# A change to a kernel

A Trainium2 kernel in raw Bass. Each change is traced through the code before it is run; then its result is given, and at the end why.

## The inputs

From the reference program:

~~~python
kernel_name = 'mk_xattn_seq_d4_seqx_r4_e2b37e'
~~~

The reference program's inputs, by name, type and shape:

~~~text
x: float32 [2, 1024, 256]
ctx_1024: float32 [2, 77, 256]
itok_BxS_0_255: int32 [2, 1024]
mask_Bx1x1xS2_if1: int32 [2, 1, 1, 77]
L0_xattn_w_qkv: float32 [256, 768]
L0_xattn_b_qkv: float32 [768]
L0_xattn_w_ckv: float32 [256, 512]
L0_xattn_b_ckv: float32 [512]
L0_xattn_g1: float32 [256]
L0_xattn_be1: float32 [256]
L0_xattn_g2: float32 [256]
L0_xattn_be2: float32 [256]
L0_xattn_gf: float32 [256]
L0_xattn_bf: float32 [256]
L0_xattn_w1: float32 [256, 1024]
L0_xattn_b1: float32 [1024]
L0_xattn_w2: float32 [1024, 256]
L0_xattn_b2: float32 [256]
L1_xattn_Wq: float32 [3, 256, 256]
L1_xattn_bq: float32 [3, 256]
L1_xattn_Wk: float32 [3, 256, 256]
L1_xattn_bk: float32 [3, 256]
L1_xattn_Wv: float32 [3, 256, 256]
L1_xattn_bv: float32 [3, 256]
L1_xattn_gamma: float32 [3, 256]
L1_xattn_beta: float32 [3, 256]
L1_xattn_Wff: float32 [3, 256, 256]
L1_xattn_bff: float32 [3, 256]
L2_xattn_gamma_q: float32 [256]
L2_xattn_gamma_kv: float32 [256]
L2_xattn_Wq: float32 [256, 256]
L2_xattn_Wk: float32 [256, 256]
L2_xattn_Wv: float32 [256, 256]
L2_xattn_Wo: float32 [256, 256]
L3_xattn_wv: float32 [16, 16]
L3_xattn_wk: float32 [16, 16]
L3_xattn_wq: float32 [16, 16]
L3_xattn_w_out: float32 [256, 256]
L3_xattn_b_out: float32 [256]
L3_xattn_g1: float32 [256]
L3_xattn_beta1: float32 [256]
L3_xattn_w_ff1: float32 [256, 1024]
L3_xattn_b_ff1: float32 [1024]
L3_xattn_w_ff2: float32 [1024, 256]
L3_xattn_b_ff2: float32 [256]
L3_xattn_g2: float32 [256]
L3_xattn_beta2: float32 [256]
~~~

## The kernel

This version passes the check below. Parts that the changes do not touch are left out, as marked.

~~~python
from contextlib import ExitStack
import concourse.bass as bass
from concourse import mybir
F32 = mybir.dt.float32
F32R = mybir.dt.float32r
BF16 = mybir.dt.bfloat16
I32 = mybir.dt.int32
ALU = mybir.AluOpType
ACT = mybir.ActivationFunctionType
AX = mybir.AxisListType
ds = bass.ds
B, T, D, F, SC = 2, 1024, 256, 1024, 77
P = 128
TOK = B * T
NT = TOK // P
TB = T // P
CH = 512
# ... lines 18 to 22 left out
COLS = {"L0q": 0, "L0k": 2, "L0c": 4, "L0f": 6, "L1q": 14, "L1k": 20, "L3f": 26, "g1": 34, "be1": 36,
# ... lines 24 to 34 left out
class LoadSems:
    def __init__(self, s):
        (self.x, self.w0, self.w1a, self.w1b, self.w1c, self.w2, self.w3, self.ctx, self.masks, self.cleared,
         self.out) = s[0:11]
        self.x_chunks = s[11:15]
class NormSems:
    def __init__(self, s):
        self.step, self.var_ready, self.std_ready, self.scale_ready, self.normed, self.weighted, self.finished = s
class TurnSems:
    def __init__(self, s):
        self.turned, self.taken = s
class SquareSems:
    def __init__(self, s):
        self.product2, self.taken2 = s
class FeedForwardSems:
    def __init__(self, s):
        self.hid_product, self.hid_ready, self.hid_high, self.hid_split, self.hid_used, self.added, \
            self.x_high, self.x_split = s
class SplitSems:
    def __init__(self, s):
# ... lines 55 to 62 stand in the diff
         self.max_ready, self.max_split, self.cleared, self.summed, self.denominated, self.tile_summed,
         self.denominators_copied, self.first_rows) = s[0:15]
        self.loaded = s[15:22]
        self.rows_sent = s[22:25]
        self.triangle = s[25]
class WindowSems:
    def __init__(self, s):
        (self.ctx_moments, self.ctx_rooted, self.ctx_scaled, self.ctx_turned, self.ctx_taken, self.kv_product,
         self.kv_copied, self.kv_split, self.moments, self.rooted, self.scaled, self.turned, self.taken, self.q_product,
         self.q_taken, self.k_gathered, self.k_used, self.v_gathered, self.v_taken, self.weighed, self.summed,
         self.o_turned, self.o_taken, self.o_product, self.added) = s
class QuerySems:
    def __init__(self, s):
        (self.x_turned, self.x_taken, self.product, self.rounded, self.taken, self.split, self.v_product, self.v_taken,
         self.v_stored) = s
class HotSems:
    def __init__(self, s):
        self.squared, = s
class ContextSems:
    def __init__(self, s):
        self.key_product, self.keys_ready, self.value_product, self.values_ready, self.zeros_found = s
class LayerSems:
    def __init__(self, s):
        (self.turned, self.taken, self.f_product, self.f_taken, self.split, self.v_product, self.v_taken,
         self.v_ready, self.encoded, self.keyed, self.diagonal, self.scored, self.centred, self.raised, self.summed,
         self.weighed, self.p_turned, self.p_taken, self.valued, self.added) = s[0:20]
        self.stored, self.v_stored = s[20:24], s[24:28]
class FeatureItem:
    def __init__(self, mms, n, func, bias, reverse, dst):
        self.mms, self.n, self.func, self.bias, self.reverse, self.dst = mms, n, func, bias, reverse, dst
class ValueItem:
    def __init__(self, mms, p, row, g, dst):
        self.mms, self.p, self.row, self.g, self.dst = mms, p, row, g, dst
class KeyTile:
    def __init__(self, c, kind, j, diag, q0, first, last, index):
        self.c, self.kind, self.j, self.diag, self.q0 = c, kind, j, diag, q0
        self.first, self.last, self.index = first, last, index
class Attention:
    def __init__(self, dh, n, ctx, self_keys, causal, window, scale, masked, query_mask):
        self.dh, self.n, self.ctx, self.self, self.causal = dh, n, ctx, self_keys, causal
        self.window, self.scale, self.masked, self.query_mask = window, scale, masked, query_mask
class LayerItems:
    def __init__(self, features, values):
        self.features, self.values = features, values
class Weights:
    def __init__(self, qkv=None, ckv=None, w1=None, w2=None, out=None, bd=None):
        self.qkv, self.ckv, self.w1, self.w2, self.out, self.bd = qkv, ckv, w1, w2, out, bd
# ... lines 110 to 112 left out
def program(nc, ctx, a, out):
    def sb(name, shape, dt=F32):
        return ctx.enter_context(nc.sbuf_tensor(name, shape, dt))
    def lasting(prefix, n):
        return [ctx.enter_context(nc.semaphore(f"{prefix}_{i}")) for i in range(n)]
    sets = [[ctx.enter_context(nc.semaphore(f"set{r}_{i}")) for i in range(SEMAPHORES)] for r in range(3)]
    taken = {}
    def sems(stage, kind, count):
        n = taken.get(stage, 0)
        taken[stage] = n + count
        assert taken[stage] <= SEMAPHORES
        return kind(sets[stage % 3][n:n + count])
# ... lines 125 to 127 left out
    Y = sb("y_tok", [P, NT * D])
    XT = sb("x_feat", [P, NT * D])
    WA = sb("w_even", [P, 6656])
    WB = sb("w_odd", [P, 4096])
    RA = sb("rows_even", [P, len(ROWS_L3) + 1, D])
    RB = sb("rows_odd", [P, len(ROWS_L1), D])
    STK = sb("stacks", [P, 2, 8192], F32R)
    VS = sb("v_group", [P, 2, 1152])
    OT = sb("o_feat", [P, CH])
    OD = sb("o_denom", [64, CH])
    SCR = sb("scratch", [P, CH])
    MB = sb("mask_rows", [P, TOK], BF16)
    COL = sb("cols", [P, NCOLS])
# ... lines 141 to 147 left out
    CAUSAL_SCR = [SCR[:, :], MB[:, CH:3 * CH].bitcast(F32)]
    ONES = sb("ones", [P, 32])
    ONES_ROW = sb("ones_row", [1, P])
# ... lines 151 to 155 left out
    NB = sb("minus_mean_rstd", [P, NT])
# ... lines 157 to 164 left out
    KB = sb("key_bias", [P, NT])
# ... lines 166 to 171 left out
    PS = ctx.enter_context(nc.psum_tensor("banks", [P, 8, CH], F32))
# ... lines 173 to 176 left out
    PB = XT[:, :].rearrange("p (s r h n) -> p s r h n", s=2, r=2, h=2)
# ... lines 178 to 193 left out
    def need(e, sem, value):
        if not (isinstance(value, int) and value <= 0):
            e.wait_ge(sem, value)
# ... lines 197 to 265 left out
    def ln(stage):
        return sems(stage, NormSems, 7)
# ... lines 268 to 271 left out
    def ln_steps(e, s, src, mode, eps, add=None, weighted=None, arrived=None):
# ... lines 273 to 310 left out
    def ln_vector(e, s, src, mode, eps, add=None, weighted=None, arrived=None):
# ... lines 312 to 330 left out
    def normalise(e, s, c, src, dst, mode):
        e.wait_ge(s.scale_ready, c + 1)
        for t in range(4 * c, 4 * c + 4):
            z = e.activation(dst[:, t, :], src[:, t, :], ACT.Identity, scale=RS[:, t:t + 1],
                             bias=0.0 if mode == "rms" else NB[:, t:t + 1])
        z.then_inc(s.normed, 1)
    def ln_scalar(e, s, src, dst, mode, tn=None, cols=None):
        for c in range(NC + 2):
# ... lines 339 to 342 left out
            if tn is not None and c > 1:
                take_turned(e, tn, c - 2, cols)
    def turn_chunk(e, s, c, src, ready=None):
        if ready is not None:
# ... lines 347 to 353 left out
    def take_turned(e, s, c, cols=None):
        for k in range(KT):
            n = 2 * c + k
            scale, bias = cols or (None, None)
            e.wait_ge(s.turned, n + 1)
            e.activation(XTF[:, k, c * CH:(c + 1) * CH], PS[:, 4 + n % 4, :], ACT.Identity,
                         scale=1.0 if scale is None else COL[:, scale + k:scale + k + 1],
                         bias=0.0 if bias is None else COL[:, bias + k:bias + k + 1]).then_inc(s.taken, 1)
    def turn_tensor(e, s, src, ready=None):
# ... lines 363 to 367 left out
    def turn_square_tensor(e, tn, sq, w, src, ready=None):
# ... lines 369 to 376 left out
    def turn_ctx_tensor(e, s, src, ready=None, value=1):
        if ready is not None:
# ... lines 379 to 382 left out
                            ID[0:SC, 0:SC]).then_inc(s.turned, 1)
    def turn_ctx_scalar(e, s):
        e.wait_ge(s.turned, B * KT)
        e.activation(CTXT[:, :, :].rearrange("p k (b n) -> p k b n", b=B),
# ... lines 387 to 399 stand in the diff
            assert len(feat) == len(vals)
            for it, v in zip(feat, vals):
                yield True, it, nf
                yield False, v, nv
                nf, nv = nf + 1, nv + 1
    def project_tensor(e, s, sections):
        for is_feature, it, i in in_order(sections):
            if is_feature:
                need(e, s.left, i - 3)
                for j, (l, r) in enumerate(it.mms):
                    m = e.matmul(PS[0:P, i % 4, 0:it.n], l, r, start=(j == 0), stop=(j == len(it.mms) - 1))
                m.then_inc(s.product, 1)
            else:
                need(e, s.v_taken, i - 3)
                for sl, mms in it.mms:
                    for j, (l, r) in enumerate(mms):
                        m = e.matmul(PS[0:it.p, 4 + i % 4, sl], l, r, start=(j == 0), stop=(j == len(mms) - 1))
                m.then_inc(s.v_product, 1)
# ... lines 418 to 451 stand in the diff
                value(it, i)
# ... lines 453 to 470 stand in the diff
            loads.append((feat + val + 1, load_context if k == 0 and not A.self else load_first, feat, val))
        nf = nv = 0
# ... lines 473 to 479 stand in the diff
                loads[k][1](e, A, pieces[k])
                pieces[k] += 1
# ... lines 482 to 494 stand in the diff
                    load(k, pieces[k] + 1)
# ... lines 496 to 504 stand in the diff
            c = b * (T // CH) + half
            for m in range(KT):
                if diag:
                    mms = [(w, XTF[:, m, c * CH:(c + 1) * CH])]
                else:
                    mms = [(w[:, k, off + m * P:off + (m + 1) * P], XTF[:, k, c * CH:(c + 1) * CH]) for k in range(KT)]
                its.append(FeatureItem(
                    mms=mms, n=CH, func=func, bias=0.0 if bias is None else COL[:, bias + m:bias + m + 1],
                    reverse=dst is k3_dst, dst=dst(b, m)[:, :, half * CH:(half + 1) * CH]))
        return its
    def c_items(w, off, dst, bias, func, diag=False):
        its = []
        for m in range(KT):
# ... lines 518 to 521 left out
            its.append(FeatureItem(
                mms=mms, n=B * SC, func=func, bias=0.0 if bias is None else COL[:, bias + m:bias + m + 1],
                reverse=dst is c3_dst, dst=dst(m)))
# ... lines 525 to 538 left out
    def vc_items(w, off, rowv, dst, ngroup, diag=False):
# ... lines 540 to 549 left out
    def attention(stage, dh, groups, ctx_keys=False, self_keys=False, causal=False, window=False, scale=1.0,
                  masked=False, query_mask=False, constants_kept=False, norm=None, twice=None):
        A = Attention(dh=dh, n=groups, ctx=ctx_keys, self_keys=self_keys, causal=causal, window=window, scale=scale,
                            masked=masked, query_mask=query_mask)
        A.sums = dh == 64 and self_keys
        A.s = sems(stage, AttentionSems, 26)
        A.nh = 4 if dh == 16 else 2
        A.slots = (3 if self_keys else 7) if dh == 16 else (2 if self_keys else 3)
        A.turn = 3
        A.loop = False
        A.ahead = 1 if self_keys else 2
        A.pairs = A.nh // 2
        A.tiles = []
# ... lines 563 to 572 left out
        A.triangles = 0
# ... lines 574 to 576 left out
        A.nt = len(A.tiles)
        A.nt0 = sum(t.c == 0 for t in A.tiles)
        A.steps = A.nt * A.pairs
        A.chunks = []
# ... lines 581 to 588 left out
        A.halved = self_keys and dh == 64
        A.norm, A.twice = norm, twice
        A.halves = [[i for i, (kind, h, of, _) in enumerate(A.chunks)
                     if (kind == "ctx" or of[0][0] < TB // 2) == (c == 0)] for c in range(2)]
        A.outs = ("E",) if dh == 16 else ("D", "E")
        A.parts = 3 if dh == 16 else 2
        A.work = [order(A, r) for r in range(-1, A.n + 1)]
        q_loads, kv_loads = (3, 4 * (ctx_keys + self_keys)) if dh == 16 else (3, 4)
        A.loads = q_loads + kv_loads * self_keys
        if dh == 64 and self_keys:
            A.loads = 4
        A.first_loads = (4 if dh == 16 else 7) * (not self_keys) + 4 * (dh == 64 and self_keys)
        A.constants_kept = constants_kept
        A.first_in_front = dh == 64
# ... lines 603 to 698 left out
    def load_group(e, A, g, u, pieces=(0, 1, 2, 3), cols=slice(0, T)):
# ... lines 700 to 719 left out
        else:
# ... lines 721 to 723 left out
            loads = [(0, qa[0:64, :, cols], rows(Q2, 0)), (1, qa[64:P, :, cols], rows(Q2, 1))]
            if A.self:
                loads += [(0, ka[0:64, :, cols], rows(K2, 0)), (1, ka[64:P, :, cols], rows(K2, 0))]
            loads += [(2, qb[0:64, :, cols], rows(Q2, 0))]
            if A.self:
                loads += [(2, kb[0:64, :, cols], rows(K2, 1)),
                          (3, VS[:, u, 0:1024], V64.rearrange("b g p t w -> (b g) p (t w)")[g])]
            for piece, dst, src in loads:
                if piece in pieces:
                    e.dma_start(dst, src).then_inc(A.s.loaded[u + 2] if A.self and piece >= 2 else sem, 16)
    def load_context(e, A, piece):
# ... lines 735 to 739 left out
        elif A.dh == 16:
            k = slot16(A, 0)[1]
            row = sum(16 * (k1 - k0) for k0, k1 in K_RUNS[:piece])
# ... lines 743 to 745 left out
        else:
            ka, kb = (x.bitcast(F32) for x in slot64(A, 0)[2:])
            dst, part = [(ka[0:64], 0), (ka[64:P], 0), (kb[0:64], 1)][piece]
            for b in range(B):
                e.dma_start(dst[:, 4 * b:4 * b + 4, 0:SC],
                            C2[part, :, b].rearrange("(h d) n -> d h n", d=64)).then_inc(sem, 16)
# ... lines 752 to 754 left out
    def send_maximum_rows(e, A, g):
# ... lines 756 to 761 left out
        for part in range(A.parts):
            if A.dh == 16:
                dst, src = slot16(A, u)[0][K16 + part:K16 + part + 1], MP[0:32, g % 3, part, :]
            else:
                dst, src = slot64(A, u)[1][64 + part:65 + part].bitcast(F32), MPR[0:16, g % 3, part, :].bitcast(F32)
            e.dma_start(dst.rearrange("o h (t n) -> o (h t) n", n=P), src).then_inc(s.rows_sent[g % 3], 16)
    def send_first_rows(e, A, c):
# ... lines 769 to 773 left out
        for part in range(A.parts):
            for h in range(A.nh):
                rows = slice(TB * h + 4 * c, TB * h + 4 * c + 4)
                if A.dh == 16:
                    dst, src = slot16(A, 0)[0][K16 + part:K16 + part + 1], MP[rows, 0, part, :]
                else:
                    dst, src = slot64(A, 0)[1][64 + part:65 + part].bitcast(F32), MPR[rows, 0, part, :].bitcast(F32)
                e.dma_start(dst[:, h:h + 1, c * CH:(c + 1) * CH].rearrange("o h (t n) -> o (h t) n", n=P), src)\
                    .then_inc(s.first_rows, 16)
    def attention_sync(e, A):
        s = A.s
        def load(g):
            if A is at3 and g == A.n // B:
                second_batch_stored(e)
            if g < A.n:
                need(e, s.pv_tile, (g - A.slots + 1) * A.nt)
                load_group(e, A, g, slot_of(A, g))
        def send_rows(g):
# ... lines 792 to 797 stand in the diff
            send_first_rows(e, A, 0)
        if not A.window and not A.halved:
            send_rows(0)
        for g in range(first + 1, lead + 1):
# ... lines 802 to 834 left out
    def attention_gpsimd(e, A):
        s = A.s
        for r in range(A.n if A.sums else 0):
            for t in A.tiles:
                e.wait_ge(s.p_ready, r * A.steps + t.index + 1)
                p, total = PB[:, t.index % 2, 0, :, :], PSUMS[:, t.c, :, :]
# ... lines 841 to 849 left out
    def triangle_gpsimd(e, A):
        for g in range(A.n):
            for t in A.tiles:
                for pair in range(A.pairs if t.diag else 0):
                    e.wait_ge(A.s.p_ready, g * A.steps + t.index * A.pairs + pair + 1)
                    p = PB[:, t.index % 2, pair, :, 0:P]
# ... lines 856 to 897 left out
    def attention_tensor(e, A):
# ... lines 899 to 946 left out
        def run(i, r):
# ... lines 948 to 961 left out
            if A.halved and r == 0:
                e.wait_ge(s.first_rows, 16 * A.parts * A.nh)
            elif not A.window:
                e.wait_ge(s.rows_sent[r % 3], (i + (r // 3 + 1 - (A.halved and r % 3 == 0))) * (16 * A.parts))
            for idx in range(A.nt + 1):
# ... lines 967 to 969 left out
                if A.halved and r == 0 and idx == A.nt0:
                    e.wait_ge(s.first_rows, 2 * 16 * A.parts * A.nh)
# ... lines 972 to 986 left out
    def norm_scalar(e, nm, idx):
# ... lines 988 to 990 left out
        for t in {10: (0, 1), 11: (2,), 12: (3, 4), 13: (5,), 14: (6,), 15: (7,)}.get(idx, ()):
            e.wait_ge(nm.scale_ready, t // 4 + 1)
            z = e.activation(Y3[:, t, :], X[:, t, :], ACT.Identity, scale=RS[:, t:t + 1], bias=NB[:, t:t + 1])
# ... lines 994 to 1009 left out
    def twice_vector(e, n2, nf, idx):
# ... lines 1011 to 1016 left out
        if idx in (9, 11):
# ... lines 1018 to 1020 left out
            second_moments(e, n2, c)
            variance(e, nf, c)
    def attention_scalar(e, A):
        s = A.s
        def run(i, r):
            if r in (-1, A.n):
                return
            g = i * A.turn + r
            for t in A.tiles:
                for pair in range(A.pairs):
                    st = t.index * A.pairs + pair
                    e.wait_ge(s.gated if A.window else s.s_ready, g * A.steps + (st + 1))
                    need(e, s.pv_tile, g * A.nt + (t.index - 1))
                    if A.sums:
                        need(e, s.tile_summed, g * A.nt + (t.index - 1))
                    dst = PB[:, t.index % 2, pair, :, 0:CH - t.q0]
                    if A.window:
                        e.activation(dst, dst, ACT.Square, scale=A.scale).then_inc(s.p_ready, 1)
                    else:
                        bias = 0.0
                        if A.masked:
                            b = g // (A.n // B)
                            col = b if t.kind == "ctx" else b * TB + t.j
                            bias = KB[:, col:col + 1]
                        e.activation(dst, PS[:, 2 * (st % 2):2 * (st % 2) + 2, 0:CH - t.q0], ACT.Exp, scale=A.scale,
                                     bias=bias).then_inc(s.p_ready, 1)
                if A.norm is not None and r == A.n - 1:
                    norm_scalar(e, A.norm, t.index)
                if A.twice is not None and r == A.n - 1:
                    twice_scalar(e, A.twice[0], t.index)
        each_step(A, e, run)
    def maximum_part(e, A, i, n, bank, g, scratches, last):
# ... lines 1053 to 1073 left out
        else:
            at = 0
            for qt, half in qt:
                wide = min(CH, (qt + 1) * P - half * CH)
                if qt // 4 == half:
                    m = e.tensor_tensor_reduce(CAUSAL_SCR[i % 2][:, at:at + wide], PS[:, bank, at:at + wide],
# ... lines 1080 to 1089 left out
    def maximum_split(e, A, v, bank):
# ... lines 1091 to 1097 left out
        if A.dh == 16:
            p2, p3 = (MP[0:w, v, k, :] for k in (1, 2))
            e.tensor_tensor(mt, mt, p1, ALU.subtract)
# ... lines 1101 to 1103 left out
            e.tensor_tensor(p3, mt, p2, ALU.subtract).then_inc(s.max_split, 1)
        else:
            e.tensor_tensor(MPR[0:w, v, 1, :], mt, p1.bitcast(F32), ALU.subtract).then_inc(s.max_split, 1)
    def attention_vector(e, A):
# ... lines 1108 to 1111 left out
        def gate(t, r, g):
# ... lines 1113 to 1116 left out
            e.scalar_tensor_tensor(PB[:, t.index % 2, r, :, :], PS[:, 2 * (st % 2):2 * (st % 2) + 2, :], 0.0, win,
                                   ALU.max, ALU.mult).then_inc(s.gated, 1)
        def part_of_max(i, n, bank, g, last):
            maximum_part(e, A, i, n, bank, g, (SCR[:, :], WA[:, 5248:5248 + CH]), last)
# ... lines 1121 to 1134 left out
        def output(w, n, bank, g, c):
# ... lines 1136 to 1144 left out
            b = g // per
            dst = Y[:, :].rearrange("p (b c j g w) -> p b c j g w", b=B, c=2, j=4, g=per)[
                :, ds(b, 1), c, :, ds(g % per, 1), :].rearrange("p o j q (h w) -> p (o j q) h w", h=A.nh)
            rc = RC[:, 0:4 * A.nh].rearrange("p (j h) -> p j h", j=4).unsqueeze(3).broadcast_to([P, 4, A.nh, A.dh])
            e.tensor_tensor(dst, o[:, :, :, 0:A.dh], rc, ALU.mult).then_inc(s.chunk_free, 1)
# ... lines 1150 to 1156 stand in the diff
                        gate(A.tiles[idx], pair, g)
                for w, dg, k, n, bank in items:
                    if w == "C":
                        last = A.nt0 if k == 0 else A.nt
                        e.wait_ge(s.pv_tile, (g + dg) * A.nt + last)
                        e.tensor_copy(OT[:, :], PS[:, 4 + k if A.dh == 16 else 4, :]).then_inc(s.copied, 1)
# ... lines 1163 to 1170 left out
                    elif w == "M":
                        if A.halved and (r, dg) == (0, 0):
                            e.wait_ge(s.first_rows, 16 * A.parts * A.nh)
# ... lines 1174 to 1176 left out
                if A.norm is not None and r == A.n - 1:
                    norm_vector(e, A.norm, idx)
                if A.twice is not None and r == A.n - 1:
                    twice_vector(e, *A.twice, idx)
        each_step(A, e, run)
    HID = [SCR[:, :], OT[:, :]]
# ... lines 1183 to 1186 left out
    def split_high(e, s, w, half):
        for i in range(4 * half, 4 * half + 4):
            a = slice(CH * i, CH * (i + 1))
            h = e.activation(W_H[:, a], w[:, a], ACT.Copy)
        h.then_inc(s.w_high, 1)
    def split_low(e, s, w, half):
        e.wait_ge(s.w_high, half + 1)
        for i in range(4 * half, 4 * half + 4):
            a = slice(CH * i, CH * (i + 1))
            h = e.tensor_tensor(W_L[:, a], w[:, a], W_H[:, a].bitcast(F32), ALU.subtract)
        h.then_inc(s.w_low, 1)
    def split_tokens_scalar(e, s, tn, c, k):
        e.wait_ge(tn.taken, KT * c + k + 1)
        need(e, s.hid_product, (c - 1) * MT_F)
        e.activation(XH[:, c % 2, k], XTF[:, k, c * CH:(c + 1) * CH], ACT.Copy).then_inc(s.x_high, 1)
    def split_tokens_vector(e, s, c, k):
        e.wait_ge(s.x_high, KT * c + k + 1)
        e.tensor_tensor(XL[:, c % 2, k], XTF[:, k, c * CH:(c + 1) * CH], XH[:, c % 2, k].bitcast(F32), ALU.subtract)\
            .then_inc(s.x_split, 1)
    def ffn_tensor(e, s, sp, between):
        w1h, w1l = (w[:, 0:2048].rearrange("p (k n) -> p k n", k=KT) for w in (W_H, W_L))
        w2h, w2l = (w[:, 2048:4096].rearrange("p (m n) -> p m n", m=MT_F) for w in (W_H, W_L))
        def hidden(i):
# ... lines 1210 to 1216 left out
            for k in range(KT):
                for w, x in ((w1h, XH), (w1h, XL), (w1l, XH)):
                    mm = e.matmul(PS[:, i % 3, :], w[:, k, ms], x[:, c % 2, k, :],
                                  start=k == 0 and w is w1h and x is XH, stop=k == KT - 1 and w is w1l)
# ... lines 1221 to 1242 left out
    def ffn_scalar(e, s, func, col, between):
        for i in range(NC * MT_F):
# ... lines 1245 to 1247 left out
            bias = COL[:, col + m:col + m + 1]
            e.activation(HID[i % 2], PS[:, i % 3, :], func, bias=bias).then_inc(s.hid_ready, 1)
            need(e, s.hid_used, i - 3)
            e.activation(HID_H[:, i % 4, :], PS[:, i % 3, :], func, bias=bias).then_inc(s.hid_high, 1)
# ... lines 1252 to 1266 left out
    def take_alone(e, s, c, k, bank, cols):
        e.wait_ge(s.turned, KT * c + k + 1)
        scale, bias = cols or (None, None)
        e.activation(XTF[:, k, c * CH:(c + 1) * CH], PS[:, bank, :], ACT.Identity,
                     scale=1.0 if scale is None else COL[:, scale + k:scale + k + 1],
                     bias=0.0 if bias is None else COL[:, bias + k:bias + k + 1]).then_inc(s.taken, 1)
# ... lines 1273 to 1305 left out
    def first_ffn_tensor(e, s, sp, cs, nf, tn):
        def turn_one(c, k):
            e.wait_ge(nf.normed, 2 * c + 2)
# ... lines 1309 to 1579 left out
    KROWS = 103
# ... lines 1581 to 1591 left out
    def context_tensor(e, s):
# ... lines 1593 to 1598 left out
        ones, bias = ONES_ROW[0:1, 0:KROWS], row(RB, ROWS_L1, "bv0")
# ... lines 1600 to 1647 left out
    def layer_numbers(front):
        turns, features, values = {}, {}, {}
# ... lines 1650 to 1675 left out
    def layer_tensor(e, s, nm, l, front, items, A):
        turns, features, values = layer_numbers(front)
# ... lines 1678 to 1705 left out
        def value(c, j):
# ... lines 1707 to 1712 left out
            m.then_inc(s.v_product, 1)
        def forward(c, p):
# ... lines 1715 to 1722 left out
            m.then_inc(s.v_product, 1)
# ... lines 1724 to 1794 left out
    def layer_scalar(e, s, nm, l, front):
        turns, features, values = layer_numbers(front)
        norm = -1 if front else 1
        def take(kind, c, cols=None):
            for k in range(KT):
                n = turns[kind, c, k]
                e.wait_ge(s.turned, n + 1)
                scale, bias = cols or (None, None)
                e.activation(XTF[:, k, c * CH:(c + 1) * CH], PS[:, 2 + n % 2, :], ACT.Identity,
                             scale=1.0 if scale is None else COL[:, scale + k:scale + k + 1],
                             bias=0.0 if bias is None else COL[:, bias + k:bias + k + 1]).then_inc(s.taken, 1)
        def take_mask(c):
            n = turns["mask", c, 0]
            e.wait_ge(s.turned, n + 1)
            e.activation(MB[:, c * CH:(c + 1) * CH], PS[:, 2 + n % 2, :], ACT.Copy).then_inc(s.taken, 1)
        def take_queries(c, m):
# ... lines 1811 to 1814 left out
            e.activation(QT[:, c % 2, m, :], PS[:, n % 2, :], ACT.Relu, bias=COL[:, at:at + 1]).then_inc(s.f_taken, 1)
        def take_projected(c, j):
            n, i = features["f", c, j], 4 * c + j
            at = COLS["L1q" if j < 2 else "L1k"] + 2 * (l + 1) + j % 2
            bias = COL[:, at:at + 1]
# ... lines 1820 to 1822 left out
            if i >= 4:
                e.wait_ge(s.stored[i % 4], 16 * (i // 4))
            e.activation(LPART[i % 4][:, 0, :], PS[:, n % 2, :], ACT.Relu, bias=bias).then_inc(s.f_taken, 1)
# ... lines 1826 to 1869 left out
    def layer_vector(e, s, nm, l, front, items, A):
        turns, features, values = layer_numbers(front)
# ... lines 1872 to 1880 left out
        def centre(t):
# ... lines 1882 to 1886 left out
            e.tensor_tensor(PROB[t % 2][:, 0:4 * SC].rearrange("p (h n) -> p h n", h=4), o,
                            MX[:, 0:4].unsqueeze(2).broadcast_to([P, 4, SC]), ALU.subtract).then_inc(s.centred, 1)
# ... lines 1889 to 1899 left out
        def leaky(c, p):
# ... lines 1901 to 1903 left out
            e.wait_ge(s.v_product, n + 1)
            e.tensor_tensor(y, value_bank(front, n).rearrange("p (t d) -> p t d", t=2),
                            row(RB, ROWS_L1, f"bff{l}").unsqueeze(1).broadcast_to([P, 2, D]), ALU.add).then_inc(s.v_taken, 1)
# ... lines 1907 to 1919 left out
        def split(c, j):
            i = 4 * c + j
            e.wait_ge(s.f_taken, features["f", c, j] + 1)
            e.tensor_tensor(LPART[i % 4][:, 1, :], LBUF[:, i % 2, :], LPART[i % 4][:, 0, :].bitcast(F32), ALU.subtract)\
                .then_inc(s.split, 1)
        def value(c, j):
            n, i = values["v", c, j], 4 * c + j
            e.wait_ge(s.v_product, n + 1)
            if i >= 4:
                e.wait_ge(s.v_stored[i % 4], 16 * (i // 4))
            e.tensor_tensor(LVAL[i % 4], value_bank(front, n)[:, 0:D], items.values[c][j].row, ALU.add).then_inc(s.v_taken, 1)
            e.drain()
            e.tensor_scalar(LVAL[i % 4], LVAL[i % 4], 0.0, None, ALU.max).then_inc(s.v_ready, 1)
# ... lines 1933 to 1983 left out
    def layer_gpsimd(e, s, nm, l, front, A):
        turns, features, values = layer_numbers(front)
# ... lines 1986 to 2026 left out
    def layer_sync(e, s, items, A):
        for c in range(NC):
            for j in range(4):
                i = 4 * c + j
                if i == 8:
                    for u in range(4):
                        e.wait_ge(s.v_stored[u], 32)
                    e.wait_ge(A.s.cleared, 1)
                    load_group(e, A, 0, 0, (3,))
                e.wait_ge(s.split, i + 1)
                e.dma_start(items.features[c][j].dst, LPART[i % 4].bitcast(F32)).then_inc(s.stored[j], 16)
                e.wait_ge(s.v_ready, i + 1)
                e.dma_start(items.values[c][j].dst, LVAL[i % 4].rearrange("p (g w) -> p g w", g=2)).then_inc(s.v_stored[j], 16)
                if c in (1, 2) and j > 0:
                    if j == 1:
                        e.wait_ge(s.stored[0], 16 * c + 16)
                        e.wait_ge(s.stored[2], 16 * c)
# ... lines 2044 to 2046 left out
        for u in range(4):
            e.wait_ge(s.stored[u], 16 * NC)
            e.wait_ge(s.v_stored[u], 16 * NC)
# ... lines 2050 to 2083 left out
    def window_prepare_scalar(e, hot):
# ... lines 2085 to 2089 left out
        for j in range(NEAR):
            e.activation(HOT[0:SC, j, :], IDX[0:SC, :], ACT.Square, bias=SHIFT[0:SC, j:j + 1]).then_inc(hot.squared, 1)
# ... lines 2092 to 2096 left out
    def query_part(i, k):
        it = query_items[i]
# ... lines 2099 to 2106 left out
    def window_tensor(e, s, z):
# ... lines 2108 to 2148 left out
        def contexts():
            for i in range(KT):
                (l, r), = query_items[i].mms
                m = e.matmul(PS[:, (7, 5)[i], 0:B * SC], l, r, start=True, stop=True, skip_group_check=True)
                m.then_inc(z.product, 1)
            for b, it in enumerate(context_values):
# ... lines 2155 to 2157 left out
                m.then_inc(z.v_product, 1)
# ... lines 2159 to 2170 left out
        def new_queries(c, m):
# ... lines 2172 to 2175 left out
            if c == 2:
                e.wait_ge(s.v_taken, NT)
            e.wait_ge(z.x_taken, n + 1)
            need(e, z.taken, KT + n if c < 2 else KT + n - 1 if c == 3 else 0)
            e.matmul(PS[:, bank, :], W3.bd[3], XQ[:, m, :], start=True, stop=True).then_inc(z.product, 1)
# ... lines 2181 to 2199 left out
        e.wait_ge(z.v_taken, B)
# ... lines 2201 to 2239 left out
    def window_scalar(e, s, z):
        def evaluate(i):
            it = query_items[i]
            e.wait_ge(z.product, i + 1)
            if i >= 3 and i != KT + 4:
                e.wait_ge(query_stored[query_slot(i)], 16 * ((i - (i > KT + 4)) // 3))
            e.activation(query_part(i, 0), query_product(i), ACT.Copy).then_inc(z.rounded, 1)
        def take_turned_queries(c, k):
# ... lines 2248 to 2250 left out
            if n == 0:
                e.wait_ge(z.v_stored, 16 * B)
            e.activation(XQ[:, k, :], PS[:, query_banks(c)[0][k], :], ACT.Copy).then_inc(z.x_taken, 1)
        def take(u):
            e.wait_ge(s.turned, u + 1)
            need(e, s.q_product, u - 1)
            e.activation(XU[:, u % 2], PS[:, 4, :].rearrange("p (k n) -> p k n", k=KT), ACT.Copy).then_inc(s.taken, 1)
# ... lines 2258 to 2268 left out
        def take_values(t):
            e.wait_ge(s.v_gathered, t + 1)
            need(e, s.summed, t - 3)
            e.activation(VN[:, t // 2 % 2, t % 2], V_NEAR, ACT.Copy).then_inc(s.v_taken, 1)
        def take_back(u):
            e.wait_ge(s.o_turned, u + 1)
            need(e, s.o_product, u - 1)
            e.activation(OU[:, u % 2], PS[:, 6, :].rearrange("p (k n) -> p k n", k=KT), ACT.Copy).then_inc(s.o_taken, 1)
        e.wait_ge(s.ctx_turned, 1)
        e.activation(CTXGT.rearrange("p k (b n) -> p k b n", b=B),
                     PS[:, 6, :].rearrange("p (k b n) -> p k b n", k=KT, b=B)[:, :, :, 0:SC], ACT.Copy).then_inc(s.ctx_taken, 1)
# ... lines 2280 to 2327 left out
    def window_vector(e, s, z):
        def split(i):
            r = QF[:, i % 2, 0:query_items[i].n]
            e.wait_ge(z.rounded, i + 1)
            e.tensor_tensor(r, query_product(i), query_part(i, 0), ALU.subtract).then_inc(z.taken, 1)
# ... lines 2333 to 2335 left out
            e.tensor_tensor(query_part(i, 2), r, query_part(i, 1), ALU.subtract).then_inc(z.split, 1)
        def context_value(b):
            it = context_values[b]
            e.wait_ge(z.v_product, b + 1)
            dst = VC[b][0:it.p, :].rearrange("p (h w) -> p h w", w=32)[:, :, 0:16]
            src = PS[0:it.p, 2 + b, 0:D].rearrange("p (h w) -> p h w", h=16)
            e.tensor_copy(dst, src).then_inc(z.v_taken, 1)
# ... lines 2343 to 2403 left out
        e.tensor_tensor(KV_L[0:SC], KV_F[0:SC], KV_H[0:SC].bitcast(F32), ALU.subtract).then_inc(s.kv_split, 1)
        moments(1)
        for u in range(UNITS):
# ... lines 2407 to 2416 left out
            if u >= UNITS - 2:
                split(KT + u - UNITS + 2)
            if u > 2:
                add(u - 3)
        split(KT + 2)
        add(UNITS - 3)
        split(KT + 3)
        add(UNITS - 2)
        split(KT + 4)
        add(UNITS - 1)
        for i in range(KT + 5, KT + 2 * NC):
            split(i)
    def window_gpsimd(e, s):
        for t in range(NT):
            u, i = divmod(t, 2)
            e.wait_ge(s.weighed, u + 1)
            e.wait_ge(s.v_taken, t + 1)
# ... lines 2434 to 2441 left out
    def window_sync(e, z, A):
        def store(i):
            it = query_items[i]
            e.wait_ge(z.split, i + 1)
            e.dma_start(it.dst, QP[query_slot(i)][:, :, 0:it.n]).then_inc(query_stored[query_slot(i)], 16)
        for b, it in enumerate(context_values):
            e.wait_ge(z.v_taken, b + 1)
            e.dma_start(it.dst, VC[b][0:it.p, :].rearrange("p (g w) -> p g w", g=it.g)).then_inc(z.v_stored, 16)
# ... lines 2450 to 2452 left out
        e.wait_ge(z.v_stored, 16 * B)
# ... lines 2454 to 2469 left out
    turn = lambda n: sems(n, TurnSems, 2)
    sq = lambda n: sems(n, SquareSems, 2)
    ff = lambda n: sems(n, FeedForwardSems, 8)
    ln1 = [ln(5), ln(7), ln(9)]
    at1 = [None] + [attention(4 + 2 * l, 64, 4, self_keys=True, scale=0.125, masked=True, query_mask=True,
                              constants_kept=l == 2, norm=ln1[l]) for l in (1, 2)]
    ly = [sems(5 + 2 * l, LayerSems, 28) for l in (0, 1)]
# ... lines 2477 to 2483 stand in the diff
    ln3, ln3o = ln(12), ln(12)
    tn0, tn0c, tn0f = turn(1), turn(1), turn(4)
    tn1f, sq1 = turn(9), sq(9)
    tn3o, tn3f = turn(12), turn(12)
    sq3 = sq(12)
    ff0, ff3 = ff(4), ff(12)
    sp0, sp3 = sems(4, SplitSems, 2), sems(12, SplitSems, 2)
    W0_FF, W3_FF = WA[:, 2560:6656], WA[:, 0:4096]
    ID_F, RELU = ACT.Identity, ACT.Relu
    bv0, bcv0 = row(RA, ROWS_L0, "bv"), row(RA, ROWS_L0, "bcv")
    sections0 = [(q_items(b, W0.qkv, 0, q3_dst, COLS["L0q"], ID_F) + q_items(b, W0.qkv, D, k3_dst, COLS["L0k"], ID_F),
# ... lines 2495 to 2500 stand in the diff
        q, k, v = [], [], []
        for b in range(B):
            q += q_items(b, w["q"], 0, q2_dst, COLS["L1q"] + 2 * l, RELU)
            k += q_items(b, w["k"], 0, k2_dst, COLS["L1k"] + 2 * l, RELU)
            v += v_items(b, w["v"], 0, bv, V64, 2, 0)
        items1.append(LayerItems(features=[q[2 * c:2 * c + 2] + k[2 * c:2 * c + 2] for c in range(NC)],
                                 values=[v[4 * c:4 * c + 4] for c in range(NC)]))
# ... lines 2508 to 2512 left out
    col = lambda scale, bias, l=0: (COLS[scale] + 2 * l, None if bias is None else COLS[bias] + 2 * l)
    block = ctx.enter_context(nc.Block())
    @block.sync
    def _(e):
        nxt = lambda: next_stage(e, "sync")
        load_sync(e)
        nxt()
# ... lines 2520 to 2526 stand in the diff
        nxt()
        load_layer(e, 1, ld.w1b)
        e.wait_ge(ld.w1b, 64)
        nxt()
# ... lines 2531 to 2556 left out
    def _(e):
# ... lines 2558 to 2561 left out
        clear_slots(e, at0)
        nxt()
        context_prepare_gpsimd(e)
        triangle_gpsimd(e, at0)
# ... lines 2566 to 2712 left out
~~~

## The check

Each version is built for the chip and then run in the instruction-level simulator with its race detector on. The run must end, and the outputs must be finite and agree with the reference within bounds. A version can fail by a data race, a semaphore race, a deadlock, NaN or inf, wrong values, a read of memory that it has not written, or a refusal by the build. The simulator fills memory that was never written with NaN and refuses most reads of bytes that still belong to an earlier tile. The race detector takes semaphore waits and drains, with what follows from them, as order. Queue order serves between TensorE's matmuls and transposes, except in the row-tile case below; on another engine it does not order a compute instruction's write after an earlier compute instruction's read, whatever the distance. It also counts as data races, when nothing orders them, two engines on one PSUM bank and 32-partition quadrant, reads included; two matmuls from different row tiles of one tiling mode into one bank and quadrant; and two Pool instructions in which different Q7 cores both read or both write the same 16 partitions, the cores being counted from each operand's start partition. A wait on an engine's compute instruction covers its earlier compute instructions. Most reads of SBUF or PSUM bytes last written under another tensor's name are refused, padding included.

## Change 1, to the kernel above

~~~diff
--- before.py
+++ after.py
@@ -55,8 +55,10 @@
         self.w_high, self.w_low = s
 class ProjectSems:
     def __init__(self, s):
-        self.product, self.left, self.split, self.second_part, self.v_product, self.v_taken, self.v_ready = s[0:7]
-        self.stored, self.v_stored, self.first_part = s[7:11], s[11:15], s[15]
+        self.product, self.left, self.split, self.second_part, self.v_product, self.v_taken, self.first_part = s
+class StoreSems:
+    def __init__(self, s):
+        self.parts, self.values = s[0:6], s[6:11]
 class AttentionSems:
     def __init__(self, s):
         (self.s_ready, self.p_ready, self.gated, self.pv_tile, self.copied, self.chunk_ready, self.chunk_free,
@@ -387,13 +389,13 @@
                      PS[:, 3, :].rearrange("p (k b n) -> p k b n", k=KT, b=B)[:, :, :, 0:SC],
                      ACT.Copy).then_inc(s.taken, 1)
     RBUF = Y[:, 0:1024].rearrange("p (s n) -> p s n", s=2)
-    P3 = Y[:, 1024:4096].bitcast(BF16).rearrange("p (s k n) -> p s k n", s=4, k=3)
-    P2 = [x.rearrange("p (k n) -> p k n", k=2) for x in
-          [Y[:, 1024 * i:1024 * (i + 1)].bitcast(F32R) for i in (1, 2, 3)] + [STK[:, 1, 0:1024]]]
-    VT = [SCR[:, :], OT[:, :], VS[:, 1, P:P + CH], VS[:, 1, P + CH:P + 2 * CH]]
-    def part(parts, it, i, k):
-        k = parts - 1 - k if it.reverse else k
-        return (P3[:, i % 4] if parts == 3 else P2[i % 4])[:, k, 0:it.n]
+    SPARE = WB[:, 2048 + P:2048 + P + 1536]
+    P3 = [x.bitcast(BF16).rearrange("p (k n) -> p k n", k=3) for x in
+          [Y[:, 1024 + 768 * i:1792 + 768 * i] for i in range(4)] + [SPARE[:, 768 * i:768 * (i + 1)] for i in range(2)]]
+    VT = [OT[:, :], VS[:, 1, P:P + CH], VS[:, 1, P + CH:P + 2 * CH]] + CAUSAL_SCR
+    RING, V_RING = len(P3), len(VT)
+    def part(it, i, k):
+        return P3[i % RING][:, 2 - k if it.reverse else k, 0:it.n]
     def in_order(sections):
         nf = nv = 0
         for feat, vals in sections:
@@ -418,34 +420,34 @@
     def project_scalar(e, s, sections):
         def second(it, i):
             e.wait_ge(s.left, i + 1)
-            e.activation(part(3, it, i, 1), RBUF[:, i % 2, 0:it.n], ACT.Copy).then_inc(s.second_part, 1)
+            e.activation(part(it, i, 1), RBUF[:, i % 2, 0:it.n], ACT.Copy).then_inc(s.second_part, 1)
         last = None
         for is_feature, it, i in in_order(sections):
             if not is_feature:
                 continue
             e.wait_ge(s.product, i + 1)
-            if i >= 4:
-                e.wait_ge(s.stored[i % 4], 16 * (i // 4))
-            e.activation(part(3, it, i, 0), PS[:, i % 4, 0:it.n], it.func, bias=it.bias).then_inc(s.first_part, 1)
+            if i >= RING:
+                e.wait_ge(part_stored[i % RING], 16 * (i // RING))
+            e.activation(part(it, i, 0), PS[:, i % 4, 0:it.n], it.func, bias=it.bias).then_inc(s.first_part, 1)
             if last is not None:
                 second(*last)
             last = it, i
         second(*last)
     def project_vector(e, s, sections):
-        for v in VT[0:min(4, sum(len(x[1]) for x in sections))]:
+        for v in VT:
             e.memset(v, 1.0)
         e.drain()
         def value(v, i):
             e.wait_ge(s.v_product, i + 1)
-            if i >= 4:
-                e.wait_ge(s.v_stored[i % 4], 16 * (i // 4))
-            dst = VT[i % 4][0:v.p, 0:512].rearrange("p (h w) -> p h w", w=32)[:, :, 0:16]
+            if i >= V_RING:
+                e.wait_ge(value_stored[i % V_RING], 16 * (i // V_RING))
+            dst = VT[i % V_RING][0:v.p, 0:512].rearrange("p (h w) -> p h w", w=32)[:, :, 0:16]
             src = PS[0:v.p, 4 + i % 4, 0:D].rearrange("p (h w) -> p h w", h=16)
             r = v.row[0:v.p, :].rearrange("p (h w) -> p h w", h=16)
             e.tensor_tensor(dst, src, r, ALU.add).then_inc(s.v_taken, 1)
         def third(it, i):
             e.wait_ge(s.second_part, i + 1)
-            e.tensor_tensor(part(3, it, i, 2), RBUF[:, i % 2, 0:it.n], part(3, it, i, 1), ALU.subtract).then_inc(s.split, 1)
+            e.tensor_tensor(part(it, i, 2), RBUF[:, i % 2, 0:it.n], part(it, i, 1), ALU.subtract).then_inc(s.split, 1)
         last = None
         for is_feature, it, i in in_order(sections):
             if not is_feature:
@@ -453,18 +455,18 @@
                 continue
             e.wait_ge(s.first_part, i + 1)
             need(e, s.split, i - 1)
-            e.scalar_tensor_tensor(RBUF[:, i % 2, 0:it.n], PS[:, i % 4, 0:it.n], it.bias, part(3, it, i, 0),
+            e.scalar_tensor_tensor(RBUF[:, i % 2, 0:it.n], PS[:, i % 4, 0:it.n], it.bias, part(it, i, 0),
                                    ALU.add, ALU.subtract).then_inc(s.left, 1)
             if last is not None:
                 third(*last)
             last = it, i
         third(*last)
-    def project_sync(e, s, sections, parts, relu, A):
-        def stored_after(feat, val):
-            for u in range(4):
-                need(e, s.stored[u], 16 * ((feat + 3 - u) // 4))
-            for u in range(4):
-                need(e, s.v_stored[u], 16 * ((val + 3 - u) // 4))
+    def stored_after(e, feat, val):
+        for u in range(RING):
+            need(e, part_stored[u], 16 * ((feat + RING - 1 - u) // RING))
+        for u in range(V_RING):
+            need(e, value_stored[u], 16 * ((val + V_RING - 1 - u) // V_RING))
+    def project_sync(e, s, sections, A):
         loads, feat, val = [], 0, 0
         for k, (f, v) in enumerate(sections[:-1]):
             feat, val = feat + len(f), val + len(v)
@@ -473,7 +475,7 @@
         pieces = [0] * len(loads)
         def load(k, upto):
             if pieces[k] == 0:
-                stored_after(*loads[k][2:])
+                stored_after(e, *loads[k][2:])
                 if k == 0:
                     e.wait_ge(A.s.cleared, 1)
             while pieces[k] < upto:
@@ -482,13 +484,12 @@
         for number, (is_feature, it, i) in enumerate(in_order(sections)):
             if is_feature:
                 e.wait_ge(s.split, i + 1)
-                src = P3[:, i % 4] if parts == 3 else P2[i % 4].bitcast(F32)
-                e.dma_start(it.dst, src[:, :, 0:it.n]).then_inc(s.stored[i % 4], 16)
+                e.dma_start(it.dst, P3[i % RING][:, :, 0:it.n]).then_inc(part_stored[i % RING], 16)
                 nf += 1
             else:
-                e.wait_ge(s.v_ready if relu else s.v_taken, i + 1)
-                e.dma_start(it.dst, VT[i % 4][0:it.p, 0:it.g * 128].rearrange("p (g w) -> p g w", g=it.g))\
-                    .then_inc(s.v_stored[i % 4], 16)
+                e.wait_ge(s.v_taken, i + 1)
+                e.dma_start(it.dst, VT[i % V_RING][0:it.p, 0:it.g * 128].rearrange("p (g w) -> p g w", g=it.g))\
+                    .then_inc(value_stored[i % V_RING], 16)
                 nv += 1
             for k, x in enumerate(loads):
                 if number + 1 >= x[0] and pieces[k] < LOAD_PIECES:
@@ -496,9 +497,8 @@
         for k in range(len(loads)):
             if pieces[k] < LOAD_PIECES:
                 load(k, LOAD_PIECES)
-        stored_after(nf, nv)
     def project(stage):
-        return sems(stage, ProjectSems, 16)
+        return sems(stage, ProjectSems, 7)
     def q_items(b, w, off, dst, bias, func, diag=False):
         its = []
         for half in range(T // CH):
@@ -792,6 +792,8 @@
             send_maximum_rows(e, A, g)
         first = 1 if A.self else 2
         lead = A.slots - 1 if A.self else 3
+        if A is at0:
+            stored_after(e, *items0)
         for g in range(1, first + 1):
             load(g)
         if A.halved and not A.first_in_front:
@@ -1150,7 +1152,12 @@
         def run(i, r):
             if r == -1 and A.first_in_front:
                 return
+            if A is at0 and r == -1:
+                for u in (3, 4):
+                    e.wait_ge(value_stored[u], 16 * (items0[1] // V_RING))
             g = i * A.turn + r
+            if A is at0 and r == 0:
+                stored_after(e, *items0)
             for idx, items in enumerate(numbered(A, i, r)):
                 if A.window and r not in (-1, A.n) and idx < A.nt:
                     for pair in range(A.pairs):
@@ -2477,7 +2484,8 @@
     ln02, ln0f = ln(4), ln(4)
     at0 = attention(3, 16, 8, ctx_keys=True, self_keys=True, causal=True, scale=0.25, twice=(ln02, ln0f))
     at3 = attention(11, 16, 8, ctx_keys=True, scale=0.0625, masked=True)
-    p0 = project(2)
+    p0, stored0 = project(2), sems(3, StoreSems, 11)
+    part_stored, value_stored = stored0.parts, stored0.values
     wd, hot, wq = sems(10, WindowSems, 25), sems(9, HotSems, 1), sems(10, QuerySems, 9)
     cx = sems(4, ContextSems, 5)
     ln0 = ln(1)
@@ -2495,6 +2503,7 @@
                   v_items(b, W0.qkv, 2 * D, bv0, V16, 4, 1)) for b in range(B)]
     sections0[0] = (c_items(W0.ckv, 0, c3_dst, COLS["L0c"], ID_F) + sections0[0][0],
                     vc_items(W0.ckv, D, bcv0, V16, 4) + sections0[0][1])
+    items0 = [sum(len(x[k]) for x in sections0) for k in range(2)]
     items1 = []
     for l in (1, 2):
         w, bv = W1[l], row(RB, ROWS_L1, f"bv{l}")
@@ -2520,7 +2529,7 @@
         e.wait_ge(ld.w0, 48)
         load_more(e)
         nxt()
-        project_sync(e, p0, sections0, 3, False, at0)
+        project_sync(e, p0, sections0, at0)
         nxt()
         attention_sync(e, at0)
         e.wait_ge(ld.w1c, 32)
~~~

### Trace

1. Hunks in order.
 - `ProjectSems` shrinks from 16 to 7 names; `StoreSems` holds 6 + 5 semaphores.
 - `P3` becomes six buffers: four in `Y[:, 1024:4096]`, two in `SPARE` of `WB`. `P2` goes. `VT` becomes five buffers: `OT`, two in `VS[:, 1]`, and `CAUSAL_SCR` (`SCR`, part of `MB`).
 - `project_scalar` and `project_vector` take the new rings; all five `VT` are memset.
 - `stored_after` moves out of `project_sync`, whose two store lines use the new semaphores.
 - The final `stored_after(nf, nv)` goes; `project` asks for 7.
 - `attention_sync` and `attention_vector` wait for the stores in `at0`.
 - `stored0` comes from stage 3's set; `items0` counts the items; the call changes.

2. Shapes. `Y[:, 1024 + 768 * i:1792 + 768 * i]` for i = 0..3 gives 1024:1792, 1792:2560, 2560:3328 and 3328:4096. Each has 768 fp32 = 1536 bf16 = 3 × 512. `RBUF` is `Y[:, 0:1024]`, so it is disjoint. `SPARE` is `WB[:, 2176:3712]`, 1536 columns, two halves of 768, inside 4096. `VS[:, 1, 128:640]` and `640:1152` end at the row's end. `MB[:, CH:3 * CH].bitcast(F32)` is 1024 bf16 = 512 fp32, and the value copy uses columns 0:512. All views stay under their own tensor names, and the memset covers the padding that the store sends.

3. Item counts. `q_items` gives 2 halves × `KT` = 2, so 4, and q plus k gives 8 per batch. `c_items` adds `KT` = 2. Features are 10 + 8 = 18. `assert len(feat) == len(vals)` makes values 18 wherever that line governs the section. So `items0` would be [18, 18].

4. Feature ring. i = 0..5 write with no store wait. At i = 6 the scalar waits `part_stored[0]` >= 16; at i = 12, 32; at i = 17, slot 5 >= 16 * 2 = 32, after stores 5 and 11. Parts 0 and 1 are written by the scalar after that wait. Part 2 is written by the vector behind `e.wait_ge(s.second_part, i + 1)`, so it follows the same wait. PSUM banks still go by `i % 4`, under `need(e, s.left, i - 3)`. The ring's length does not touch that wait, and six slots are safe.

5. Value ring. At i = 5 the vector waits `value_stored[0]` >= 16; at i = 17, slot 2 >= 48, after items 2, 7 and 12. PSUM 4 + i % 4 is still read after `v_product`, and freed by `v_taken`. This closes.

6. Could a wait be met by a mixture of increments? Each slot has its own semaphore. A slot's next store is issued only after the producer has waited for the previous one. The Trainium skill's DMA page warns that two DMAs in flight on one semaphore let a partial count pass. Here at most one per semaphore is in flight, so every multiple of 16 means landed data.

7. Final counts in `stored_after` with (18, 18). Features: (18 + 5 − u) // 6 gives 3 for every u in 0..5, correct. Values: (18 + 4 − u) // 5 gives 4, 4, 4, 3, 3 for items 0,5,10,15 / 1,6,11,16 / 2,7,12,17 / 3,8,13 / 4,9,14. The vector's early wait is 16 * (18 // 5) = 48 for u = 3, 4, which equals the true final counts. No wait is unreachable, so no hang comes from here.

8. With the last `stored_after` removed, stores may still read their buffers in stage 3. The question is who overwrites these bytes first.
 - `SCR` and `MB`: the maxima at r = −1. The vector first waits `value_stored[3]` and `[4]`.
 - `OT`: `e.tensor_copy(OT[:, :], ...)` and `Y`: `output`. The vector runs `stored_after(e, *items0)` at r == 0 before the items. At r = −1 there is no group yet whose output could be copied.
 - `VS[:, 1]`: loads for later groups. The sync engine runs `stored_after` before `for g in range(1, first + 1): load(g)`.
 - `XT` through `PB`: not a store buffer.
 - `SPARE`: group 2's load comes behind the same `stored_after`, and `load_layer(e, 1, ld.w1b)` comes after `attention_sync(e, at0)`, which contains the wait.

9. DRAM read-after-write: the group 1 load reads rows that the projection stored. The same sync wait covers all 18 + 18 stores. Group 0 is loaded in stage 2 after `stored_after(e, *loads[k][2:])`, with counts for the first section of 10 and 10: features (10 + 5 − u) // 6 = 2, 2, 2, 2, 1, 1, which is right for items 0..9.

10. Is stage 3's set usable in stage 2? `project_sync` already waits `A.s.cleared` and increments at0's `loaded` semaphores in stage 2, and those live in the set `3 % 3`. So that set is clean before stage 2. At its other end, both sync and vector wait for the final counts within stage 3, so no increment is outstanding when the set is later cleared. `next_stage` itself is left out.

11. Set size. Stage 3 takes 26 + 11 = 37 under `assert taken[stage] <= SEMAPHORES`. Printed demands elsewhere: stage 5 takes 7 + 28 = 35; stage 10 takes 25 + 9 = 34; stage 4 takes 14 + 8 + 2 + 2 + 5 = 31. So the constant is at least 35, and its value is left out. Three sets of 37 are 111 of the 256 semaphores on the core, of which some are reserved, so hardware room is likely not the limit. This stays a risk and is not shown to fail.

12. `SPARE` contents. `load_more(e)` runs before the projection and its destinations are left out, as are the weights' positions in `WB`. Nothing printed puts live data in 2176:3712 in stage 2. `context_prepare_gpsimd`, in stage 3, is also unprinted; a write of it to a store buffer would race. `MB[:, CH:3 * CH]` is already attention scratch in stage 3, and `take_mask` fills it only in the later layer, so mask contents in these columns are not needed here.

13. Names. `part_stored`, `value_stored` and `items0` are assigned before the block's functions run. Printed uses of `P2`, `v_ready` and `relu` in the projection are gone. `StoreSems` slices 0:6 and 6:11 match `RING` = 6 and `V_RING` = 5.

14. Weighing. No printed line fails. The riskiest new access is the r = −1 maxima writing `SCR` and `MB` while stores may still read them, closed by `e.wait_ge(value_stored[u], 16 * (items0[1] // V_RING))`. Residual risk lies in the unprinted `SEMAPHORES`, then in `SPARE`'s other users. The forecast is a pass.

Verdict before the run: it passes the check (chance of passing: 70 in 100).

### Result

The version passed the check. It also gave the right result on a Trainium2 chip.

## Why change 1 passed

A near version failed with a data race:

~~~text
RaceCondition: Single-core race (core 0)
READ(x_feat) without proper synchronization with prior op WRITE(x_feat) which is DVE instruction #48, but this READ is only synchronized with DVE instructions through #44.
Prior Instruction I-13064 : DVE Memset out=[dt.float32@x_feat_set:[[4096, 128], [1, 512]]] mode=Const constant=1065353216 
Current Instruction I-2199 :  PE Matmult out=[dt.float32@banks_set+1024:[[4096, 128], [1, 512]]] in=[dt.float32@x_feat_set:[[4096, 128], [1, 512]], dt.float32@w_even_set:[[6656, 128], [1, 128]]] start_tensor_calc=True stop_tensor_calc=False tile_size=(128, 128) tile_position=(0, 0) 
~~~

From that version to this one:

~~~diff
--- before.py
+++ after.py
@@ -391,9 +391,7 @@
     RBUF = Y[:, 0:1024].rearrange("p (s n) -> p s n", s=2)
     SPARE = WB[:, 2048 + P:2048 + P + 1536]
-    PB_WORDS = PB.rearrange("p i u h n -> p (i u h n)").bitcast(F32)
     P3 = [x.bitcast(BF16).rearrange("p (k n) -> p k n", k=3) for x in
           [Y[:, 1024 + 768 * i:1792 + 768 * i] for i in range(4)] + [SPARE[:, 768 * i:768 * (i + 1)] for i in range(2)]]
-    VT = [OT[:, :], VS[:, 1, P:P + CH], VS[:, 1, P + CH:P + 2 * CH]] + \
-        [PB_WORDS[:, CH * i:CH * (i + 1)] for i in range(2)]
+    VT = [OT[:, :], VS[:, 1, P:P + CH], VS[:, 1, P + CH:P + 2 * CH]] + CAUSAL_SCR
     RING, V_RING = len(P3), len(VT)
     def part(it, i, k):
@@ -1031,6 +1029,4 @@
                 return
             g = i * A.turn + r
-            if A is at0 and r == 0:
-                stored_after(e, *items0)
             for t in A.tiles:
                 for pair in range(A.pairs):
@@ -1157,4 +1153,7 @@
             if r == -1 and A.first_in_front:
                 return
+            if A is at0 and r == -1:
+                for u in (3, 4):
+                    e.wait_ge(value_stored[u], 16 * (items0[1] // V_RING))
             g = i * A.turn + r
             if A is at0 and r == 0:
~~~

The easiest place to break this was the choice of memory for the fourth and fifth value buffers. `project_vector` begins with `for v in VT:` / `e.memset(v, 1.0)`, which no printed semaphore wait precedes, so every `VT` buffer must be idle from the start of the projection.

The near version took those two from `PB_WORDS`. `PB` is a view of `XT`, and `XTF` supplies the activations in `mms=[(w[:, k, off + m * P:off + (m + 1) * P], XTF[:, k, c * CH:(c + 1) * CH])`. Its message names both sides: a DVE memset of constant 1065353216, which is 1.0, over 512 words of `x_feat`, and a PE matmul reading those words, ordered only through DVE instruction #44 while the memset is #48. Ordering the matmul after the memset would not have helped, since the ones would have replaced activations.

Here `VT` ends in `+ CAUSAL_SCR`, that is `SCR` and part of `MB`, which the printed feature matmuls do not read. The next printed user is the causal maximum in attention, and `e.wait_ge(value_stored[u], 16 * (items0[1] // V_RING))` for u = 3, 4 holds it until both buffers' last stores land: 16 * 3 = 48. The rule, that nothing may be overwritten while an unordered reader needs it, comes from the check and the message.

The trace in hindsight. The forecast was right. Step 8 decided it: it names the wait on `value_stored[3]` and `[4]` before the maxima and notes that `XT` is not a store buffer, which is the tensor on which the near version broke. It does not ask what the opening memset could overwrite while the projection's matmuls run; step 12 touches this only for `MB`.

A count in step 1 is wrong: the old `ProjectSems` held 16 semaphores under 10 names, not 16 names; the new one holds 7 under 7 names. Nothing later depends on it. Steps 3, 10, 11 and 12 rested partly on left-out lines: the value items, `next_stage`, `SEMAPHORES`, and the destinations of `load_more` and `context_prepare_gpsimd`. The pass settles that `SEMAPHORES` is at least 37, and that the simulator met no race on `SPARE` or at the set's clearing. The separate chip run gave the right result.

To carry over. When a ring of store buffers grows into borrowed memory, check both ends: what still reads those bytes when the ring is first filled, including an opening memset, and which wait holds their next writer until the last store lands.
